# A change to a kernel

A Trainium2 kernel in raw Bass. Each change is traced through the code before it is run; then its result is given, and at the end why.

## The inputs

The reference program's inputs, by name, type and shape:

~~~text
x: float32 [8, 56, 128]
ctx_1024: float32 [8, 1500, 128]
g_xattn: float32 [1]
g_ffn: float32 [1]
L0_xattn_w_q: float32 [128, 1024]
L0_xattn_w_k: float32 [128, 1024]
L0_xattn_w_v: float32 [128, 1024]
L0_xattn_w_o: float32 [1024, 128]
L0_ffn_router_w: float32 [128, 14]
L0_ffn_rms_w: float32 [14, 128]
L0_ffn_w1: float32 [14, 128, 256]
L0_ffn_w2: float32 [14, 256, 128]
L0_ffn_rms_w_s: float32 [2, 128]
L0_ffn_w1_s: float32 [2, 128, 256]
L0_ffn_w2_s: float32 [2, 256, 128]
~~~

## The kernel

This version passes the check below. Parts that the changes do not touch are left out, as marked.

~~~python
from contextlib import ExitStack
import concourse.bass as bass
from concourse import mybir
FP32 = mybir.dt.float32
FP32R = mybir.dt.float32r
BF16 = mybir.dt.bfloat16
INT32 = mybir.dt.int32
ACT = mybir.ActivationFunctionType
ALU = mybir.AluOpType
AX = mybir.AxisListType
B, Q, D = 8, 56, 128
KEYS = 1500
HEADS, HEAD = 16, 64
INNER = HEADS * HEAD
ROUTED, SHARED, HIDDEN = 14, 2, 256
EXPERTS = ROUTED + SHARED
TOKENS = B * Q
P = 128
PAIRS = B // 2
ROWS = 2 * Q
SLOT = 64
BANK = 512
KC = 12
KP = KEYS // KC
CHUNKS = INNER // P
GROUPS = HEADS // 4
SCALE = HEAD ** -0.5
MASKED = -10000.0
LN_EPS = 1e-5
RMS_EPS = 1.1920929e-07
GATE_EPS = 1e-9
MASK_FACTOR = 25.0
SCORE_LIMIT = 4900.0
CTX_COLS = KEYS * D // P
GUARD_LIMIT = SCORE_LIMIT ** 2 / (2 * SCALE ** 2 * D * P)
def head_of(group, i):
    return 8 * (group // 2) + 2 * i + group % 2
RING_JOBS = (
    ["A0", "A1"] + [f"K{s}" for s in range(4)] + ["A2", "A3"]
    + [f"K{s}" for s in range(4, 8)] + ["xnT"] + [f"K{s}" for s in range(8, HEADS)]
    + [f"M{g}" for g in range(GROUPS)]
)
for _t in range(PAIRS):
    RING_JOBS += [f"P{_t}.{half}" for half in range(2)]
    RING_JOBS += [f"C{_t}.{bb}.{odd}" for bb in range(2) for odd in range(2)]
RING_BANKS = 4
WARM_PRODUCTS = 38
SPLIT_PRODUCTS = 4
LAST_PRODUCTS = 6
FIRST_PRODUCTS = 6
FOLD_PRODUCTS = 10
WHOLE = [0, 1, 2, EXPERTS - 1]
PARTED = [e for e in range(EXPERTS) if e not in WHOLE]
FULL_SLOTS = 8
PART_SLOTS = 4
SPREAD = 3
GATE_GROUPS = [(3, 4), (4, 5), (5, 7), (7, ROUTED)]
GATE_ROWS = 32
CTX_SLOTS = 4
AHEAD = 6
G_HEAD_STEPS = 4
G_BATCH_STEPS = 1 + HEADS * G_HEAD_STEPS
DVE_MIX = f"C{PAIRS - 1}.0.1"
SPLIT_JOBS = [j for j in RING_JOBS if j[0] in "AP"]
ACT_JOBS = [j for j in RING_JOBS if j in SPLIT_JOBS or (j[0] == "C" and j != DVE_MIX)
            or j in ("K15", "M0", "M1") or (j[0] == "K" and int(j[1:]) % 2 == 0)]
DVE_JOBS = [j for j in RING_JOBS if j in SPLIT_JOBS or j not in ACT_JOBS]
STACK = SLOT + Q
def build(nc, A, out):
    ctx = ExitStack()
    with ctx:
        def sb(name, shape, dt=FP32):
            return ctx.enter_context(nc.sbuf_tensor(name, shape, dt))
        def pb(name, shape, dt=FP32):
            return ctx.enter_context(nc.psum_tensor(name, shape, dt))
        def sem(name):
            return ctx.enter_context(nc.semaphore(name))
        wkq_space = sb("wkq_space", [P, 2 * INNER])
        wkq = wkq_space[:, :].rearrange("p (n w c d) -> p n w c d", n=2, w=2, c=CHUNKS // 2)
        wvo_space = sb("wvo", [P, 2 * INNER])
        wvo = wvo_space[:, :].rearrange("p (w c d) -> p w c d", w=2, c=CHUNKS)
        wvT, wo = wvo[:, 0, :, :], wvo[:, 1, :, :]
        A_hi = sb("A_hi", [P, HEADS, D], FP32R)
        A_lo = sb("A_lo", [P, HEADS, D], FP32R)
        M = wkq_space[:, :].rearrange("p (h d) -> p h d", h=HEADS)
# ... lines 86 to 88 left out
        xnT = sb("xnT", [P, B, SLOT])
        ctx_head_space = sb("ctx_head", [P, B * D])
        ctx_head = ctx_head_space[0:STACK, :].rearrange("p (b d) -> p b d", b=B)
        ctx_headT = sb("ctx_headT", [P, B * Q])
# ... lines 93 to 109 left out
        mask = sb("mask", [P, Q], BF16)
        ident_mask = sb("ident_mask", [P, P], BF16)
# ... lines 112 to 119 left out
        columns = sb("columns", [P, EXPERTS + ROUTED + 2])
# ... lines 121 to 139 left out
        def first_weights(e):
            if e < SHARED or e in (6, 7):
                stage, place = stage_pair, e % 2
            elif e < 6:
                stage, place = first_stages[0], e - SHARED
            else:
                stage, place = first_stages[e // 4 - 1], e % 4
            return stage[:, place * HIDDEN:(place + 1) * HIDDEN]
        def second_weights(e):
            stage, place = second_stages[PARTED.index(e) // 4], PARTED.index(e) % 4
            return stage[:, place * HIDDEN:(place + 1) * HIDDEN]
# ... lines 151 to 155 left out
        half = sb("half", [ROWS, PAIRS])
# ... lines 157 to 180 left out
        def lay(space, at, rows, n):
            return space[0:rows, at:at + n]
# ... lines 183 to 199 left out
        attn_all = lay(mix_space, 0, ROWS, PAIRS * D).rearrange("p (t d) -> p t d", t=PAIRS)
        def parts(space, n):
            return [space[:, s * 2 * TOKENS:(s + 1) * 2 * TOKENS].rearrange("p (c n) -> p c n", c=2)
                    for s in range(n)]
# ... lines 204 to 208 left out
        def hidden(e):
            return hidden_slots[:, e % FULL_SLOTS, :, :]
        def hidden_part(slots, e):
            return slots[PARTED.index(e) % PART_SLOTS]
# ... lines 213 to 215 left out
        gates_dram = nc.dram_tensor("gates_dram", [ROUTED, TOKENS], FP32, kind="Internal").ap()
        g_attn_dram = nc.dram_tensor("g_attn_dram", [TOKENS, D], FP32, kind="Internal").ap()
        ring = pb("ring", [P, RING_BANKS, BANK])
        score_ps = pb("score_ps", [P, 2, BANK])
        attn_ps = pb("attn_ps", [P, BANK])
        misc_ps = pb("misc_ps", [P, BANK])
# ... lines 222 to 226 left out
        def logit_col(t):
            return first_tiles + t * ROUTED
# ... lines 229 to 234 left out
        names = """wvo_loaded x_loaded ctx_head_loaded ctx_headT_loaded columns_loaded
# ... lines 236 to 238 left out
            ring_filled act_drained dve_drained vector_steps
            ln1_var_ready ln1_rstd_ready xn_ready tanh_ready
            scores_ready shifted_ready exp_ready probs_ready attn_done x1_ready
            squares_done guard_max_ready guard_rows_ready guard_ready
            probs_zero ctx_hi_ready ctx_lo_ready
            warm_ready table_loaded h_base_ready h_scale_ready g_h_scale_ready g_h_ready g_moment_steps
            g_hT_filled g_hT_hi_ready g_hT_ready ratio_square_ready
# ... lines 246 to 254 left out
            g_probT_filled g_probT_ready g_mix_filled g_mix_ready g_out_filled g_vector_steps
            g_stored g_loaded g_x1_ready""".split()
        S = {n: sem(n) for n in names}
        wkq_loaded = [sem(f"wkq_loaded{n}") for n in range(2)]
        ctx_loaded = [sem(f"ctx_loaded{n}") for n in range(B // 2)]
        w1_loaded = [sem(f"w1_loaded{n}") for n in range(3)]
        w2_loaded = [sem(f"w2_loaded{n}") for n in range(3)]
        gates_loaded = [sem(f"gates_loaded{n}") for n in range(len(GATE_GROUPS))]
        def bank_of(job):
            return RING_JOBS.index(job) % RING_BANKS
        def evacuated(job):
            if job in DVE_JOBS:
                return S["dve_drained"], DVE_JOBS.index(job) + 1
            return S["act_drained"], ACT_JOBS.index(job) + 1
        def wait_bank_free(pe, job):
            n = RING_JOBS.index(job)
            if n >= RING_BANKS:
                pe.wait_ge(*evacuated(RING_JOBS[n - RING_BANKS]))
        def wait_filled(eng, job):
            eng.wait_ge(S["ring_filled"], RING_JOBS.index(job) + 1)
        def bank(job, cols=BANK, rows=P):
            return ring[0:rows, bank_of(job), 0:cols]
        def evacuation(job):
            kind = job.rstrip("0123456789.")
            if kind == "xnT":
                return [xnT[:, :, 0:Q]], bank(job, TOKENS).rearrange("p (b q) -> p b q", b=B)
            if kind in "AM":
                g = int(job[1:])
                return ([dst[:, 4 * g:4 * g + 4, :] for dst in {"A": (A_hi, A_lo), "M": (M,)}[kind]],
                        bank(job).rearrange("p (c d) -> p c d", c=4))
            if kind == "K":
                return [keyproj[:, int(job[1:]), :]], bank(job, B * Q)
            if kind == "P":
                g = int(job.split(".")[1])
                src = bank(job, rows=STACK).rearrange("p (c b s) -> p c b s", c=4, b=2)[:, :, :, 0:Q]
                return [dst[:, 4 * g:4 * g + 4, :].rearrange("p c (b q) -> p c b q", b=2)
                        for dst in (probs_hi, probs_lo)], src
            bb, odd = int(job.split(".")[1]), int(job.split(".")[2])
            return ([mixT[:, :, :].rearrange("p (c o) n -> p c o n", o=2)[:, :, odd, bb * Q:bb * Q + Q]],
                    bank(job, 8 * Q).rearrange("p (c q) -> p c q", c=8))
        block = ctx.enter_context(nc.Block())
        @block.sync
        def _(sp):
            def context(n):
                batches = slice(2 * n, 2 * n + 2)
                slots = slice(2 * n % CTX_SLOTS, 2 * n % CTX_SLOTS + 2)
                if 2 * n >= CTX_SLOTS:
                    sp.wait_ge(S["squares_done"], GROUPS + 2 * n + 2 - CTX_SLOTS)
                sp.dma_start(ctx_all[:, slots, :],
                             A["ctx_1024"][batches, :, :].rearrange("b k d -> b (k d)")
                             .rearrange("b (p c) -> p b c", p=P)).then_inc(ctx_loaded[n], 16)
            sp.dma_start(wkq[:, 0, :, :, :], A["wkq"][:, 0, :, :, :]).then_inc(wkq_loaded[0], 16)
            sp.dma_start(ctx_headT[:, :], A["ctx_headT"]).then_inc(S["ctx_headT_loaded"], 16)
            sp.dma_start(x_rows[:, :, :], A["x_rows"]).then_inc(S["x_loaded"], 16)
            sp.dma_start(wkq[:, 1, :, :, :], A["wkq"][:, 1, :, :, :]).then_inc(wkq_loaded[1], 16)
            sp.dma_start(columns[:, :], A["columns"]).then_inc(S["columns_loaded"], 16)
            sp.dma_start(ctx_head[:, :, :], A["ctx_head"]).then_inc(S["ctx_head_loaded"], 16)
            sp.dma_start(stage_pair[:, :], A["w1_shared"].rearrange("p e f -> p (e f)"))\
                .then_inc(S["w1_shared_loaded"], 16)
            sp.dma_start(wvo[:, :, :, :], A["wvo"]).then_inc(S["wvo_loaded"], 16)
            def first_four(n):
                e = (2, 8, 12)[n] - SHARED
                sp.dma_start(first_stages[n][:, :],
                             A["w1"][:, e:e + 4, :].rearrange("p e f -> p (e f)"))\
                    .then_inc(w1_loaded[n], 16)
            def second_four(n):
                e = PARTED[4 * n] - SHARED
                sp.dma_start(second_stages[n][:, :],
                             A["w2"][:, e:e + 4, :, :].rearrange("p e c d -> p (e c d)"))\
                    .then_inc(w2_loaded[n], 16)
            first_four(0)
            context(0)
            sp.wait_ge(S["ctx_lo_ready"], 1)
            first_four(1)
            sp.wait_ge(S["w1_scaled_ready"], SHARED)
            sp.dma_start(stage_pair[:, :], A["w1"][:, 6 - SHARED:8 - SHARED, :].rearrange("p e f -> p (e f)"))\
                .then_inc(S["w1_pair_loaded"], 16)
            context(1)
            sp.dma_start(w2_whole[:, 0:SHARED, :, :], A["w2_shared"]).then_inc(S["w2_shared_loaded"], 16)
            for n in (2, 3):
                sp.dma_start(w2_whole[:, n, :, :], A["w2"][:, WHOLE[n] - SHARED, :, :])\
                    .then_inc(S["w2_whole_loaded"], 16)
            wait_filled(sp, "M3")
            first_four(2)
            second_four(0)
            context(2)
            sp.wait_ge(S["w1_scaled_ready"], 12)
            second_four(1)
            context(3)
            sp.wait_ge(S["w1_scaled_ready"], EXPERTS)
            second_four(2)
            sp.wait_ge(S["gatesT_ready"], 1)
            sp.dma_start(gates_dram, gatesT).then_inc(S["gates_stored"], 16)
            sp.wait_ge(S["gates_stored"], 16)
            for n, (a, z) in enumerate(GATE_GROUPS):
                sp.dma_start(gate_tiles[:, a - SPREAD:z - SPREAD, :], gates_dram[a:z, :].partition_broadcast(P))\
                    .then_inc(gates_loaded[n], 16)
            for n, cols in enumerate(halves):
                sp.wait_ge(S["result_ready"], n + 1)
                sp.dma_start(out[:, cols], result[:, cols]).then_inc(S["stored"], 16)
            sp.wait_ge(S["stored"], 16 * len(halves))
        @block.gpsimd
        def _(pool):
# ... lines 358 to 410 left out
            def split_w2(experts):
                for e in experts:
                    n = PARTED.index(e)
                    weights = second_weights(e).rearrange("p (c d) -> p c d", c=2)
                    pool.wait_ge(w2_loaded[n // 4], 16)
                    nc.gpsimd.tensor_copy(w2_hi[:, n, :, :], weights)\
                        .then_inc(S["w2_hi_ready"], 1)
                    pool.wait_ge(S["w2_hi_ready"], n + 1)
                    nc.gpsimd.tensor_tensor(w2_lo[:, n, :, :], weights,
                                            w2_hi[:, n, :, :].bitcast(FP32), ALU.subtract)\
                        .then_inc(S["w2_split_ready"], 1)
            def second_scale(t):
                pool.wait_ge(S["h_base_ready"], t + 1)
                nc.gpsimd.tensor_tensor(h_scale[:, t:t + 1], h_base[:, t:t + 1],
                                        minus_half[:, 0:1], ALU.pow)\
                    .then_inc(S["h_scale_ready"], 1)
# ... lines 427 to 454 left out
            nc.gpsimd.tensor_tensor(ratio[:, :], ratio_square[:, :], half[:, :], ALU.pow)\
                .then_inc(S["ratio_ready"], 1)
            wait_filled(pool, "K15")
            rounded, remainder = (ident[0:2 * GATE_ROWS, k * GATE_ROWS:k * GATE_ROWS + SPREAD].unsqueeze(2)
                                  .to_broadcast([2 * GATE_ROWS, SPREAD, P]) for k in range(2))
# ... lines 460 to 466 left out
        def _(pe):
            pe.wait_ge(S["warm_ready"], 1)
            def keep_warm(products, dst):
                for _n in range(products):
                    nc.tensor.matmul(dst, warm[:, :], warm[:, :], start=True, stop=True)
            keep_warm(WARM_PRODUCTS, misc_ps[:, 0:P])
            pe.wait_ge(S["ident_ready"], 1)
            def fold(n, kind, left, right):
                groups = (2 * n, 2 * n + 1)
                for g in groups:
                    wait_bank_free(pe, f"{kind}{g}")
                for i in range(4):
                    for g in groups:
                        rows = slice(HEAD * (g % 2), HEAD * (g % 2) + HEAD)
                        c = head_of(g, i) // 2
                        last = nc.tensor.matmul(ring[:, bank_of(f"{kind}{g}"), i * D:(i + 1) * D],
                                                left(rows, c), right(rows, c), start=True, stop=True)
                        if i == 3:
                            last.then_inc(S["ring_filled"], 1)
            def fold_last_keys():
                pe.wait_ge(wkq_loaded[1], 16)
                fold(1, "A", lambda rows, c: wkq[rows, 1, 0, c - 4, :],
                     lambda rows, c: wkq[rows, 1, 1, c - 4, :])
            def fold_values(n):
                if n == 0:
                    pe.wait_ge(S["wvo_loaded"], 16)
                fold(n, "M", lambda rows, c: wvT[rows, c, :], lambda rows, c: wo[rows, c, :])
            pe.wait_ge(wkq_loaded[0], 16)
            for g in range(2):
                for i in range(4):
                    rows = slice(HEAD * g, HEAD * g + HEAD)
                    c = head_of(g, i) // 2
                    last = nc.tensor.matmul(ring[:, bank_of(f"A{g}"), i * D:(i + 1) * D],
                                            wkq[rows, 0, 0, c, :], wkq[rows, 0, 1, c, :],
                                            start=True, stop=True)
                last.then_inc(S["ring_filled"], 1)
            keep_warm(FOLD_PRODUCTS, misc_ps[:, 0:P])
            def project_keys(s):
                job = f"K{s}"
                if s % 4 == 0:
                    pe.wait_ge(*evacuated(f"A{s // 4}"))
                if s == 0:
                    pe.wait_ge(S["ctx_headT_hi_ready"], 1)
                    pe.wait_ge(S["ctx_headT_lo_ready"], 1)
                wait_bank_free(pe, job)
                sums = ring[:, bank_of(job), 0:B * Q]
                nc.tensor.matmul(sums, A_hi[:, s, :], ctx_headT_hi[:, :], start=True, stop=False)
                nc.tensor.matmul(sums, A_hi[:, s, :], ctx_headT_lo[:, :], start=False, stop=False)
                nc.tensor.matmul(sums, A_lo[:, s, :], ctx_headT_hi[:, :], start=False, stop=True)\
                    .then_inc(S["ring_filled"], 1)
            for s in range(4):
                project_keys(s)
            fold_last_keys()
            for s in range(4, 8):
                project_keys(s)
            pe.wait_ge(S["xn_ready"], 1)
            wait_bank_free(pe, "xnT")
            for t in range(PAIRS):
                last = nc.tensor.transpose(ring[:, bank_of("xnT"), t * ROWS:(t + 1) * ROWS],
                                           xn_rows[:, t, :], ident[0:ROWS, 0:ROWS])
            last.then_inc(S["ring_filled"], 1)
            def scores(t, half):
                if t:
                    pe.wait_ge(S["shifted_ready"], 2 * (t - 1) + half + 1)
                for bb in range(2):
                    nc.tensor.matmul(score_ps[bb * SLOT:(bb + 1) * SLOT, half, 0:8 * Q],
                                     ident_mask[:, bb * SLOT:(bb + 1) * SLOT],
                                     mask[:, :].unsqueeze(1).to_broadcast([P, 8, Q]),
                                     start=True, stop=False)
                for bb in range(2):
                    b = 2 * t + bb
                    last = nc.tensor.matmul(
                        score_ps[bb * SLOT:(bb + 1) * SLOT, half, 0:8 * Q],
                        xnT[:, b, :], keyproj[:, 8 * half:8 * half + 8, b * Q:(b + 1) * Q],
                        start=False, stop=True)
                last.then_inc(S["scores_ready"], 1)
            for s in range(8, 10):
                project_keys(s)
            pe.wait_ge(*evacuated("xnT"))
            pe.wait_ge(S["causal_ready"], 1)
            for s in (6, 7):
                pe.wait_ge(*evacuated(f"K{s}"))
            scores(0, 0)
            for s in range(10, HEADS):
                project_keys(s)
            def transpose_probs(t):
                for half in range(2):
                    pe.wait_ge(S["probs_ready"], 2 * t + half + 1)
                    job = f"P{t}.{half}"
                    wait_bank_free(pe, job)
                    for i in range(4):
                        h = 8 * half + 2 * i
                        last = nc.tensor.transpose(
                            ring[:, bank_of(job), i * P:(i + 1) * P],
                            probs[:, t % 2, h:h + 2, :].rearrange("p h s -> p (h s)"), ident[:, :])
                    last.then_inc(S["ring_filled"], 1)
                    if t == 0:
                        keep_warm(FIRST_PRODUCTS, attn_ps[:, 0:P])
            def mix_context(t, bb):
                cols = slice(bb * Q, (bb + 1) * Q)
                for n, (weights, moving) in enumerate(((ctx_hi, probs_hi), (ctx_lo, probs_hi),
                                                       (ctx_hi, probs_lo))):
                    for half in range(2):
                        if bb == 0 and n == 0:
                            pe.wait_ge(S["act_drained"], ACT_JOBS.index(f"P{t}.{half}") + 1)
                        if bb == 0 and n == 2:
                            pe.wait_ge(S["dve_drained"], DVE_JOBS.index(f"P{t}.{half}") + 1)
                    for odd in range(2):
                        job = f"C{t}.{bb}.{odd}"
# ... lines 576 to 581 left out
                        if n == 2:
                            last.then_inc(S["ring_filled"], 1)
            def transpose_guard():
                pe.wait_ge(S["guard_max_ready"], 1)
                for k in range(2):
                    last = nc.tensor.transpose(guard_rows[:, k * P:(k + 1) * P],
                                               guard_max[:, k:k + 1], ident[:, :])
                last.then_inc(S["guard_rows_ready"], 1)
            def attention_out(t, parities=range(2)):
                if t == 0:
                    pe.wait_ge(*evacuated("M3"))
                    pe.wait_ge(*evacuated("M1"))
                else:
                    pe.wait_ge(S["x1_ready"], t)
# ... lines 596 to 604 left out
            def transpose_rows(part, filled):
                tiles, cols, sums = h_parts[part]
                for t in tiles:
                    last = nc.tensor.transpose(sums[:, t * ROWS:(t + 1) * ROWS], h_rows[:, t, :],
                                               ident[0:ROWS, 0:ROWS])
                last.then_inc(filled, 1)
# ... lines 611 to 681 left out
            def router_logits(part):
                pe.wait_ge(S["hT_full_ready"], part + 1)
                for t in h_parts[part][0]:
                    last = nc.tensor.matmul(misc_ps[0:ROWS, logit_col(t):logit_col(t + 1)],
                                            hT[:, t * ROWS:(t + 1) * ROWS], router_w[:, :],
                                            start=True, stop=True)
                return last
            def hidden_products(e, cols=slice(0, TOKENS)):
                pe.wait_ge(S["w1_scaled_ready"], e + 1)
                for c in range(2):
                    hi, lo = (w[:, e, c * P:(c + 1) * P] for w in (w1_hi, w1_lo))
                    sums = ring[:, 2 * (e % 2) + c, cols]
                    nc.tensor.matmul(sums, hi, hT_hi[:, cols], start=True, stop=False)
                    nc.tensor.matmul(sums, hi, hT_lo[:, cols], start=False, stop=False)
                    last = nc.tensor.matmul(sums, lo, hT_hi[:, cols], start=False, stop=True)
                return last
            def next_hidden(e):
                pe.wait_ge(S["hidden_ready"], e - 1)
                hidden_products(e).then_inc(S["hidden_filled"], 1)
            def output_whole(e, sums, cols=slice(0, TOKENS)):
                if e < SHARED:
                    pe.wait_ge(S["w2_shared_scaled"], 1)
                    pe.wait_ge(S["hidden_ready"], e + 1)
                else:
                    pe.wait_ge(S["w2_whole_loaded"], 32)
                    pe.wait_ge(S["hidden_gated"], e - SHARED + 1)
                for c in range(2):
                    last = nc.tensor.matmul(sums, w2_whole[:, WHOLE.index(e), c, :],
                                            hidden(e)[:, c, cols], start=(e in (0, EXPERTS - 1) and c == 0),
                                            stop=(e == EXPERTS - 1 and c == 1))
                return last
# ... lines 713 to 754 left out
            def spread_gates(n):
                nc.tensor.matmul(gate_banks[n], spread[:, n, :], gates_parts, start=True, stop=True)\
                    .then_inc(S["gate_spread"], 1)
# ... lines 758 to 772 left out
                output_whole(EXPERTS - 1, last_sums[n], cols).then_inc(S["half_done"], 1)
        @block.scalar
        def _(act):
            act.wait_ge(S["warm_ready"], 1)
            nc.scalar.activation(table_probe[:, :], warm[0:1, 0:1], ACT.Exp)\
                .then_inc(S["table_loaded"], 1)
            def evacuate_own(jobs):
                for job in jobs:
                    if job in ACT_JOBS:
                        dst, src = evacuation(job)
                        wait_filled(act, job)
                        nc.scalar.activation(dst[0], src, ACT.Copy).then_inc(S["act_drained"], 1)
            def square_sum(n, column, src):
                if n:
                    act.wait_ge(S["squares_done"], n)
                rows, cols = src.shape[0], src.shape[1]
                nc.scalar.activation(square_junk[0:rows, 0:cols], src, ACT.Square,
                                     accum_out=guard_parts[0:rows, column:column + 1])\
                    .then_inc(S["squares_done"], 1)
            def context_squares(batches):
                for b in batches:
                    act.wait_ge(ctx_loaded[b // 2], 16)
                    square_sum(GROUPS + b, GROUPS + b, ctx_all[:, b % CTX_SLOTS, :])
            def softmax_exp(t, half):
                p = probs[:, t % 2, 8 * half:8 * half + 8, 0:Q]
                act.wait_ge(S["shifted_ready"], 2 * t + half + 1)
                nc.scalar.activation(p, p, ACT.Exp, scale=SCALE).then_inc(S["exp_ready"], 1)
            act.wait_ge(S["ctx_headT_loaded"], 16)
            nc.scalar.activation(ctx_headT_hi[:, :], ctx_headT[:, :], ACT.Copy)\
                .then_inc(S["ctx_headT_hi_ready"], 1)
            evacuate_own(["A0", "A1", "K0", "K2", "A2", "A3"])
            def fold_squares(g):
                act.wait_ge(*evacuated(f"A{g}"))
                square_sum(g, g, A_hi[:, 4 * g:4 * g + 4, :].rearrange("p h d -> p (h d)")
                           .bitcast(FP32))
            evacuate_own(["K4"])
            fold_squares(0)
            evacuate_own(["K6"])
            fold_squares(1)
            evacuate_own(["K8"])
            fold_squares(2)
            fold_squares(3)
            evacuate_own(["K10"])
            context_squares([0])
            evacuate_own(["K12"])
            softmax_exp(0, 0)
            evacuate_own(["K14", "K15", "M0", "M1"])
            act.wait_ge(S["columns_loaded"], 16)
            act.wait_ge(S["table_loaded"], 1)
            nc.scalar.activation(tanh_col[:, :], gate_col[:, :], ACT.Tanh).then_inc(S["tanh_ready"], 1)
            softmax_exp(0, 1)
            for t in range(PAIRS):
                evacuate_own([f"P{t}.{half}" for half in range(2)])
                if t == 0:
# ... lines 827 to 834 left out
            def round_rows(part, filled, ready):
                _tiles, cols, sums = h_parts[part]
                act.wait_ge(filled, part + 1)
                nc.scalar.activation(hT_hi[:, cols], sums[:, cols], ACT.Copy).then_inc(ready, 1)
            round_rows(0, S["hT_filled"], S["hT_hi_ready"])
            act.wait_ge(S["guard_ready"], 1)
# ... lines 841 to 878 left out
            def copy_rows(part):
                _tiles, cols, sums = h_parts[part]
                act.wait_ge(S["hT_ready"], part + 1)
                nc.scalar.activation(hT[:, cols], sums[:, cols], ACT.Copy)\
                    .then_inc(S["hT_full_ready"], 1)
# ... lines 884 to 890 left out
            def silu(e):
                act.wait_ge(S["hidden_filled"], e + 1)
                if e >= FULL_SLOTS:
                    act.wait_ge(S["expert_done"], e - FULL_SLOTS + 1)
                nc.scalar.activation(hidden(e), ring[:, 2 * (e % 2):2 * (e % 2) + 2, 0:TOKENS],
                                     ACT.Silu).then_inc(S["hidden_ready"], 1)
            def round_hidden(e):
                n = PARTED.index(e)
                act.wait_ge(S["hidden_gated"], e - SHARED + 1)
                if n >= PART_SLOTS:
                    act.wait_ge(S["expert_done"], PARTED[n - PART_SLOTS] + 1)
                nc.scalar.activation(hidden_part(hi_slots, e), hidden(e), ACT.Copy)\
                    .then_inc(S["hidden_hi_ready"], 1)
# ... lines 904 to 913 left out
            act.wait_ge(S["gatesT_filled"], 1)
            nc.scalar.activation(gates_parts, gatesT_ps, ACT.Copy).then_inc(S["gates_hi_ready"], 1)
            act.wait_ge(S["w2_split_ready"], 8)
            nc.scalar.activation(gatesT, gatesT_ps[0:ROUTED, :], ACT.Copy)\
# ... lines 918 to 929 left out
        def _(dve):
            steps = [0]
            def then_wait(instruction):
                steps[0] += 1
                instruction.then_inc(S["vector_steps"], 1)
                dve.wait_ge(S["vector_steps"], steps[0])
            def evacuate_own(jobs):
                for job in jobs:
                    if job in DVE_JOBS:
                        dst, src = evacuation(job)
                        if job in SPLIT_JOBS:
                            dve.wait_ge(S["act_drained"], ACT_JOBS.index(job) + 1)
                            nc.vector.tensor_tensor(dst[1], src, dst[0].bitcast(FP32), ALU.subtract)\
                                .then_inc(S["dve_drained"], 1)
                        else:
                            wait_filled(dve, job)
                            nc.vector.tensor_copy(dst[0], src).then_inc(S["dve_drained"], 1)
            def moments(rows):
                for t in range(PAIRS):
                    last = nc.vector.bn_stats(ln_stats[:, t, :], rows[:, t, :])
                then_wait(last)
                for t in range(PAIRS):
                    last = nc.vector.bn_aggr(ln_mv[:, t, :], ln_stats[:, t, :])
                then_wait(last)
            nc.vector.memset(warm[:, :], 0.0).then_inc(S["warm_ready"], 1)
            dve.wait_ge(S["ctx_headT_hi_ready"], 1)
            nc.vector.tensor_tensor(ctx_headT_lo[:, :], ctx_headT[:, :],
                                    ctx_headT_hi[:, :].bitcast(FP32), ALU.subtract)\
                .then_inc(S["ctx_headT_lo_ready"], 1)
            evacuate_own(["A0"])
            dve.wait_ge(S["x_loaded"], 16)
            moments(x_rows)
            nc.vector.tensor_scalar(ln_var[:, :], ln_mv[:, :, 1], LN_EPS, None, ALU.add)\
                .then_inc(S["ln1_var_ready"], 1)
            evacuate_own(["A1", "K1", "K3"])
            dve.wait_ge(S["ln1_rstd_ready"], 1)
            for t in range(PAIRS):
                last = nc.vector.tensor_scalar(xn_rows[:, t, :], x_rows[:, t, :], ln_mv[:, t, 0:1],
# ... lines 968 to 971 left out
            def half_heads(half):
                return slice(8 * half, 8 * half + 8)
            def per_head(column, half):
                return column[:, half_heads(half)].unsqueeze(2).to_broadcast([P, 8, Q])
            def softmax_shift(t, halves=(0, 1)):
                sums = [score_ps[:, half, 0:8 * Q].rearrange("p (h k) -> p h k", h=8)
                        for half in range(2)]
                for half in halves:
                    dve.wait_ge(S["scores_ready"], 2 * t + half + 1)
                    last = nc.vector.tensor_reduce(row_max[:, half_heads(half)], sums[half], AX.X,
                                                   ALU.max)
                then_wait(last)
                if t >= 2:
                    dve.wait_ge(S["ring_filled"], RING_JOBS.index(f"P{t - 2}.1") + 1)
                for half in halves:
                    nc.vector.tensor_tensor(probs[:, t % 2, half_heads(half), 0:Q], sums[half],
                                            per_head(row_max, half), ALU.subtract)\
                        .then_inc(S["shifted_ready"], 1)
            def softmax_normalise(t, halves=(0, 1)):
                for half in halves:
                    dve.wait_ge(S["exp_ready"], 2 * t + half + 1)
                    last = nc.vector.tensor_reduce(row_sum[:, half_heads(half)],
                                                   probs[:, t % 2, half_heads(half), 0:Q], AX.X, ALU.add)
                then_wait(last)
                heads = slice(8 * halves[0], 8 * halves[-1] + 8)
                then_wait(nc.vector.reciprocal(row_inv[:, heads], row_sum[:, heads]))
                for half in halves:
                    p = probs[:, t % 2, half_heads(half), 0:Q]
                    nc.vector.tensor_tensor(p, p, per_head(row_inv, half), ALU.mult)\
                        .then_inc(S["probs_ready"], 1)
            def first_residual(t):
                dve.wait_ge(S["attn_done"], t + 1)
                nc.vector.scalar_tensor_tensor(out=x1[:, t, :], in0=attn_ps[0:ROWS, 0:D],
                                               scalar=tanh_col[0:ROWS, 0:1], in1=x_rows[:, t, :],
                                               op0=ALU.mult, op1=ALU.add)\
                    .then_inc(S["x1_ready"], 1)
            def second_moments(tiles, after_step=then_wait):
                for t in tiles:
                    last = nc.vector.bn_stats(ln_stats[:, t, :], x1[:, t, :])
                after_step(last)
                for t in tiles:
                    last = nc.vector.bn_aggr(ln_mv[:, t, :], ln_stats[:, t, :])
                after_step(last)
                cols = slice(tiles[0], tiles[-1] + 1)
                return nc.vector.tensor_scalar(h_base[:, cols], ln_mv[:, cols, 1],
                                               1.0 + RMS_EPS, LN_EPS * RMS_EPS, ALU.mult, ALU.add)
            def normalised(t):
                return nc.vector.tensor_scalar(h_rows[:, t, :], x1[:, t, :], ln_mv[:, t, 0:1],
                                               h_scale[:, t:t + 1], ALU.subtract, ALU.mult)
            def subtract_hi(part, hi_ready, ready):
                _tiles, cols, sums = h_parts[part]
                dve.wait_ge(hi_ready, part + 1)
                nc.vector.tensor_tensor(hT_lo[:, cols], sums[:, cols], hT_hi[:, cols].bitcast(FP32),
                                        ALU.subtract).then_inc(ready, 1)
            evacuate_own(["A2", "A3", "K5", "K7", "xnT", "K9"])
            softmax_shift(0, [0])
            evacuate_own(["K11", "K13"])
            softmax_normalise(0, [0])
            softmax_shift(0, [1])
            softmax_normalise(0, [1])
# ... lines 1032 to 1112 left out
                def g_then_wait(instruction):
                    g_steps[0] += 1
                    instruction.then_inc(S["g_moment_steps"], 1)
                    dve.wait_ge(S["g_moment_steps"], g_steps[0])
# ... lines 1117 to 1132 left out
            def wide(col):
                return col[:, :].unsqueeze(2).to_broadcast([ROWS, PAIRS, ROUTED])
# ... lines 1135 to 1192 left out
            def subtract_hidden(e):
                n = PARTED.index(e)
                dve.wait_ge(S["hidden_hi_ready"], n + 1)
                if n >= PART_SLOTS:
                    dve.wait_ge(S["expert_done"], PARTED[n - PART_SLOTS] + 1)
                nc.vector.tensor_tensor(hidden_part(lo_slots, e), hidden(e),
                                        hidden_part(hi_slots, e).bitcast(FP32), ALU.subtract)\
                    .then_inc(S["hidden_lo_ready"], 1)
# ... lines 1201 to 1213 left out
def layouts(inputs):
    import numpy as np
    def by_head(w):
        return w.reshape(D, CHUNKS, P).transpose(2, 1, 0)
    def by_chunk(w):
        return w.reshape(CHUNKS, P, D).transpose(1, 0, 2)
    def by_expert(w1):
        return w1.transpose(1, 0, 2)
    def by_expert_chunk(w2):
        return w2.reshape(-1, 2, P, D).transpose(2, 0, 1, 3)
    i = {name: np.asarray(a) for name, a in inputs.items()}
    head = i["ctx_1024"][:, :Q, :]
    rows = head.transpose(1, 0, 2)
    wk, wq = (by_head(i[f"L0_xattn_w_{w}"]).reshape(P, 2, CHUNKS // 2, D) for w in "kq")
    gates = np.concatenate([i["g_xattn"], i["g_ffn"]])
    return {
        "ctx_1024": i["ctx_1024"],
# ... lines 1231 to 1242 left out
def kernel(**inputs):
# ... lines 1244 to 1249 left out
    for name, a in layouts(inputs).items():
        a = _np.ascontiguousarray(a)
        arrays[f"in_{name}_dram"] = a
        args[name] = nc.dram_tensor(f"in_{name}_dram", a.shape, _mybir.dt.from_np(a.dtype),
                                    kind="ExternalInput").ap()
    out = nc.dram_tensor("out_0_dram", (D, TOKENS), _mybir.dt.float32, kind="ExternalOutput").ap()
# ... lines 1256 to 1259 left out
~~~

## The check

Each version is built for the chip and then run in the instruction-level simulator with its race detector on. The run must end, and the outputs must be finite and agree with the reference within bounds. A version can fail by a data race, a semaphore race, a deadlock, NaN or inf, wrong values, a read of memory that it has not written, or a refusal by the build. The simulator fills memory that was never written with NaN and refuses most reads of bytes that still belong to an earlier tile.

## Change 1, to the kernel above

~~~diff
--- before.py
+++ after.py
@@ -35,20 +35,22 @@
 GUARD_LIMIT = SCORE_LIMIT ** 2 / (2 * SCALE ** 2 * D * P)
 def head_of(group, i):
     return 8 * (group // 2) + 2 * i + group % 2
+KEY_PIECES = [(0, 1), (1, 4), (4, CHUNKS)]
+KEY_ORDER = [0, 4, 1, 2, 3, 5] + list(range(6, HEADS))
 RING_JOBS = (
-    ["A0", "A1"] + [f"K{s}" for s in range(4)] + ["A2", "A3"]
-    + [f"K{s}" for s in range(4, 8)] + ["xnT"] + [f"K{s}" for s in range(8, HEADS)]
+    ["A0", "A1"] + [f"K{s}" for s in KEY_ORDER[0:6]] + ["A2", "A3"]
+    + [f"K{s}" for s in range(6, 10)] + ["xnT"] + [f"K{s}" for s in range(10, HEADS)]
     + [f"M{g}" for g in range(GROUPS)]
 )
 for _t in range(PAIRS):
     RING_JOBS += [f"P{_t}.{half}" for half in range(2)]
     RING_JOBS += [f"C{_t}.{bb}.{odd}" for bb in range(2) for odd in range(2)]
 RING_BANKS = 4
-WARM_PRODUCTS = 38
+WARM_PRODUCTS = 28
 SPLIT_PRODUCTS = 4
 LAST_PRODUCTS = 6
 FIRST_PRODUCTS = 6
-FOLD_PRODUCTS = 10
+FOLD_PRODUCTS = 8
 WHOLE = [0, 1, 2, EXPERTS - 1]
 PARTED = [e for e in range(EXPERTS) if e not in WHOLE]
 FULL_SLOTS = 8
@@ -63,7 +65,7 @@
 DVE_MIX = f"C{PAIRS - 1}.0.1"
 SPLIT_JOBS = [j for j in RING_JOBS if j[0] in "AP"]
 ACT_JOBS = [j for j in RING_JOBS if j in SPLIT_JOBS or (j[0] == "C" and j != DVE_MIX)
-            or j in ("K15", "M0", "M1") or (j[0] == "K" and int(j[1:]) % 2 == 0)]
+            or j in ("K15", "M0", "M1") or (j[0] == "K" and KEY_ORDER.index(int(j[1:])) % 2 == 0)]
 DVE_JOBS = [j for j in RING_JOBS if j in SPLIT_JOBS or j not in ACT_JOBS]
 STACK = SLOT + Q
 def build(nc, A, out):
@@ -76,7 +78,7 @@
         def sem(name):
             return ctx.enter_context(nc.semaphore(name))
         wkq_space = sb("wkq_space", [P, 2 * INNER])
-        wkq = wkq_space[:, :].rearrange("p (n w c d) -> p n w c d", n=2, w=2, c=CHUNKS // 2)
+        wkq = wkq_space[:, :].rearrange("p (c w d) -> p c w d", c=CHUNKS, w=2)
         wvo_space = sb("wvo", [P, 2 * INNER])
         wvo = wvo_space[:, :].rearrange("p (w c d) -> p w c d", w=2, c=CHUNKS)
         wvT, wo = wvo[:, 0, :, :], wvo[:, 1, :, :]
@@ -239,6 +241,7 @@
             ring_filled act_drained dve_drained vector_steps
             ln1_var_ready ln1_rstd_ready xn_ready tanh_ready
             scores_ready shifted_ready exp_ready probs_ready attn_done x1_ready
+            first_filled first_hi_ready first_lo_ready
             squares_done guard_max_ready guard_rows_ready guard_ready
             probs_zero ctx_hi_ready ctx_lo_ready
             warm_ready table_loaded h_base_ready h_scale_ready g_h_scale_ready g_h_ready g_moment_steps
@@ -255,7 +258,7 @@
             g_probT_filled g_probT_ready g_mix_filled g_mix_ready g_out_filled g_vector_steps
             g_stored g_loaded g_x1_ready""".split()
         S = {n: sem(n) for n in names}
-        wkq_loaded = [sem(f"wkq_loaded{n}") for n in range(2)]
+        wkq_loaded = [sem(f"wkq_loaded{n}") for n in range(len(KEY_PIECES))]
         ctx_loaded = [sem(f"ctx_loaded{n}") for n in range(B // 2)]
         w1_loaded = [sem(f"w1_loaded{n}") for n in range(3)]
         w2_loaded = [sem(f"w2_loaded{n}") for n in range(3)]
@@ -274,10 +277,17 @@
             eng.wait_ge(S["ring_filled"], RING_JOBS.index(job) + 1)
         def bank(job, cols=BANK, rows=P):
             return ring[0:rows, bank_of(job), 0:cols]
+        first_fold = score_ps[:, :, 0:D]
+        def first_factors(space):
+            return space[:, 0:8, :].rearrange("p (g i) d -> p g i d", g=2)[:, :, 0, :]
         def evacuation(job):
             kind = job.rstrip("0123456789.")
             if kind == "xnT":
                 return [xnT[:, :, 0:Q]], bank(job, TOKENS).rearrange("p (b q) -> p b q", b=B)
+            if job in ("A0", "A1"):
+                g = int(job[1:])
+                return ([dst[:, 4 * g + 1:4 * g + 4, :] for dst in (A_hi, A_lo)],
+                        bank(job)[:, D:4 * D].rearrange("p (c d) -> p c d", c=3))
             if kind in "AM":
                 g = int(job[1:])
                 return ([dst[:, 4 * g:4 * g + 4, :] for dst in {"A": (A_hi, A_lo), "M": (M,)}[kind]],
@@ -303,10 +313,13 @@
                 sp.dma_start(ctx_all[:, slots, :],
                              A["ctx_1024"][batches, :, :].rearrange("b k d -> b (k d)")
                              .rearrange("b (p c) -> p b c", p=P)).then_inc(ctx_loaded[n], 16)
-            sp.dma_start(wkq[:, 0, :, :, :], A["wkq"][:, 0, :, :, :]).then_inc(wkq_loaded[0], 16)
-            sp.dma_start(ctx_headT[:, :], A["ctx_headT"]).then_inc(S["ctx_headT_loaded"], 16)
+            def keys_and_queries(n):
+                a, z = KEY_PIECES[n]
+                sp.dma_start(wkq[:, a:z, :, :], A["wkq"][:, a:z, :, :]).then_inc(wkq_loaded[n], 16)
+            for n in range(2):
+                keys_and_queries(n)
             sp.dma_start(x_rows[:, :, :], A["x_rows"]).then_inc(S["x_loaded"], 16)
-            sp.dma_start(wkq[:, 1, :, :, :], A["wkq"][:, 1, :, :, :]).then_inc(wkq_loaded[1], 16)
+            keys_and_queries(2)
             sp.dma_start(columns[:, :], A["columns"]).then_inc(S["columns_loaded"], 16)
             sp.dma_start(ctx_head[:, :, :], A["ctx_head"]).then_inc(S["ctx_head_loaded"], 16)
             sp.dma_start(stage_pair[:, :], A["w1_shared"].rearrange("p e f -> p (e f)"))\
@@ -471,11 +484,11 @@
                     nc.tensor.matmul(dst, warm[:, :], warm[:, :], start=True, stop=True)
             keep_warm(WARM_PRODUCTS, misc_ps[:, 0:P])
             pe.wait_ge(S["ident_ready"], 1)
-            def fold(n, kind, left, right):
+            def fold(kind, n, left, right, heads=range(4)):
                 groups = (2 * n, 2 * n + 1)
                 for g in groups:
                     wait_bank_free(pe, f"{kind}{g}")
-                for i in range(4):
+                for i in heads:
                     for g in groups:
                         rows = slice(HEAD * (g % 2), HEAD * (g % 2) + HEAD)
                         c = head_of(g, i) // 2
@@ -483,29 +496,32 @@
                                                 left(rows, c), right(rows, c), start=True, stop=True)
                         if i == 3:
                             last.then_inc(S["ring_filled"], 1)
-            def fold_last_keys():
-                pe.wait_ge(wkq_loaded[1], 16)
-                fold(1, "A", lambda rows, c: wkq[rows, 1, 0, c - 4, :],
-                     lambda rows, c: wkq[rows, 1, 1, c - 4, :])
+            def key_weights(rows, c):
+                return wkq[rows, c, 0, :]
+            def query_weights(rows, c):
+                return wkq[rows, c, 1, :]
             def fold_values(n):
                 if n == 0:
                     pe.wait_ge(S["wvo_loaded"], 16)
-                fold(n, "M", lambda rows, c: wvT[rows, c, :], lambda rows, c: wo[rows, c, :])
+                fold("M", n, lambda rows, c: wvT[rows, c, :],
+                     lambda rows, c: wo[rows, c, :])
             pe.wait_ge(wkq_loaded[0], 16)
             for g in range(2):
-                for i in range(4):
-                    rows = slice(HEAD * g, HEAD * g + HEAD)
-                    c = head_of(g, i) // 2
-                    last = nc.tensor.matmul(ring[:, bank_of(f"A{g}"), i * D:(i + 1) * D],
-                                            wkq[rows, 0, 0, c, :], wkq[rows, 0, 1, c, :],
-                                            start=True, stop=True)
-                last.then_inc(S["ring_filled"], 1)
-            keep_warm(FOLD_PRODUCTS, misc_ps[:, 0:P])
+                rows = slice(HEAD * g, HEAD * g + HEAD)
+                nc.tensor.matmul(first_fold[:, g, :], key_weights(rows, 0), query_weights(rows, 0),
+                                 start=True, stop=True).then_inc(S["first_filled"], 1)
+            pe.wait_ge(wkq_loaded[1], 16)
+            fold("A", 0, key_weights, query_weights, range(1, 4))
+            def fold_last_keys():
+                pe.wait_ge(wkq_loaded[2], 16)
+                fold("A", 1, key_weights, query_weights)
             def project_keys(s):
                 job = f"K{s}"
-                if s % 4 == 0:
+                if s in (1, 5, 8, 12):
                     pe.wait_ge(*evacuated(f"A{s // 4}"))
                 if s == 0:
+                    pe.wait_ge(S["first_hi_ready"], 1)
+                    pe.wait_ge(S["first_lo_ready"], 1)
                     pe.wait_ge(S["ctx_headT_hi_ready"], 1)
                     pe.wait_ge(S["ctx_headT_lo_ready"], 1)
                 wait_bank_free(pe, job)
@@ -514,10 +530,10 @@
                 nc.tensor.matmul(sums, A_hi[:, s, :], ctx_headT_lo[:, :], start=False, stop=False)
                 nc.tensor.matmul(sums, A_lo[:, s, :], ctx_headT_hi[:, :], start=False, stop=True)\
                     .then_inc(S["ring_filled"], 1)
-            for s in range(4):
+            for s in KEY_ORDER[0:6]:
                 project_keys(s)
             fold_last_keys()
-            for s in range(4, 8):
+            for s in range(6, 10):
                 project_keys(s)
             pe.wait_ge(S["xn_ready"], 1)
             wait_bank_free(pe, "xnT")
@@ -528,11 +544,9 @@
             def scores(t, half):
                 if t:
                     pe.wait_ge(S["shifted_ready"], 2 * (t - 1) + half + 1)
-                for bb in range(2):
-                    nc.tensor.matmul(score_ps[bb * SLOT:(bb + 1) * SLOT, half, 0:8 * Q],
-                                     ident_mask[:, bb * SLOT:(bb + 1) * SLOT],
-                                     mask[:, :].unsqueeze(1).to_broadcast([P, 8, Q]),
-                                     start=True, stop=False)
+                nc.tensor.matmul(score_ps[:, half, 0:8 * Q], ident_mask[:, :],
+                                 mask[:, :].unsqueeze(1).to_broadcast([P, 8, Q]),
+                                 start=True, stop=False)
                 for bb in range(2):
                     b = 2 * t + bb
                     last = nc.tensor.matmul(
@@ -540,14 +554,14 @@
                         xnT[:, b, :], keyproj[:, 8 * half:8 * half + 8, b * Q:(b + 1) * Q],
                         start=False, stop=True)
                 last.then_inc(S["scores_ready"], 1)
-            for s in range(8, 10):
+            for s in range(10, 12):
                 project_keys(s)
             pe.wait_ge(*evacuated("xnT"))
             pe.wait_ge(S["causal_ready"], 1)
             for s in (6, 7):
                 pe.wait_ge(*evacuated(f"K{s}"))
             scores(0, 0)
-            for s in range(10, HEADS):
+            for s in range(12, HEADS):
                 project_keys(s)
             def transpose_probs(t):
                 for half in range(2):
@@ -773,6 +787,7 @@
                 output_whole(EXPERTS - 1, last_sums[n], cols).then_inc(S["half_done"], 1)
         @block.scalar
         def _(act):
+            act.dma_start(ctx_headT[:, :], A["ctx_headT"]).then_inc(S["ctx_headT_loaded"], 16)
             act.wait_ge(S["warm_ready"], 1)
             nc.scalar.activation(table_probe[:, :], warm[0:1, 0:1], ACT.Exp)\
                 .then_inc(S["table_loaded"], 1)
@@ -800,26 +815,28 @@
             act.wait_ge(S["ctx_headT_loaded"], 16)
             nc.scalar.activation(ctx_headT_hi[:, :], ctx_headT[:, :], ACT.Copy)\
                 .then_inc(S["ctx_headT_hi_ready"], 1)
-            evacuate_own(["A0", "A1", "K0", "K2", "A2", "A3"])
+            act.wait_ge(S["first_filled"], 2)
+            nc.scalar.activation(first_factors(A_hi), first_fold, ACT.Copy)\
+                .then_inc(S["first_hi_ready"], 1)
+            evacuate_own(["A0", "A1", "K0", "K1", "K3"])
             def fold_squares(g):
                 act.wait_ge(*evacuated(f"A{g}"))
                 square_sum(g, g, A_hi[:, 4 * g:4 * g + 4, :].rearrange("p h d -> p (h d)")
                            .bitcast(FP32))
-            evacuate_own(["K4"])
             fold_squares(0)
-            evacuate_own(["K6"])
+            evacuate_own(["A2", "A3", "K6"])
             fold_squares(1)
             evacuate_own(["K8"])
             fold_squares(2)
+            evacuate_own(["K10"])
             fold_squares(3)
-            evacuate_own(["K10"])
-            context_squares([0])
             evacuate_own(["K12"])
             softmax_exp(0, 0)
             evacuate_own(["K14", "K15", "M0", "M1"])
             act.wait_ge(S["columns_loaded"], 16)
             act.wait_ge(S["table_loaded"], 1)
             nc.scalar.activation(tanh_col[:, :], gate_col[:, :], ACT.Tanh).then_inc(S["tanh_ready"], 1)
+            context_squares([0])
             softmax_exp(0, 1)
             for t in range(PAIRS):
                 evacuate_own([f"P{t}.{half}" for half in range(2)])
@@ -956,12 +973,15 @@
             nc.vector.tensor_tensor(ctx_headT_lo[:, :], ctx_headT[:, :],
                                     ctx_headT_hi[:, :].bitcast(FP32), ALU.subtract)\
                 .then_inc(S["ctx_headT_lo_ready"], 1)
-            evacuate_own(["A0"])
+            dve.wait_ge(S["first_hi_ready"], 1)
+            nc.vector.tensor_tensor(first_factors(A_lo), first_fold, first_factors(A_hi).bitcast(FP32),
+                                    ALU.subtract).then_inc(S["first_lo_ready"], 1)
+            evacuate_own(["A0", "A1"])
             dve.wait_ge(S["x_loaded"], 16)
             moments(x_rows)
             nc.vector.tensor_scalar(ln_var[:, :], ln_mv[:, :, 1], LN_EPS, None, ALU.add)\
                 .then_inc(S["ln1_var_ready"], 1)
-            evacuate_own(["A1", "K1", "K3"])
+            evacuate_own(["K4", "K2"])
             dve.wait_ge(S["ln1_rstd_ready"], 1)
             for t in range(PAIRS):
                 last = nc.vector.tensor_scalar(xn_rows[:, t, :], x_rows[:, t, :], ln_mv[:, t, 0:1],
@@ -1023,9 +1043,9 @@
                 dve.wait_ge(hi_ready, part + 1)
                 nc.vector.tensor_tensor(hT_lo[:, cols], sums[:, cols], hT_hi[:, cols].bitcast(FP32),
                                         ALU.subtract).then_inc(ready, 1)
-            evacuate_own(["A2", "A3", "K5", "K7", "xnT", "K9"])
+            evacuate_own(["K5", "A2", "A3", "K7", "K9", "xnT", "K11"])
             softmax_shift(0, [0])
-            evacuate_own(["K11", "K13"])
+            evacuate_own(["K13"])
             softmax_normalise(0, [0])
             softmax_shift(0, [1])
             softmax_normalise(0, [1])
@@ -1224,7 +1244,7 @@
     i = {name: np.asarray(a) for name, a in inputs.items()}
     head = i["ctx_1024"][:, :Q, :]
     rows = head.transpose(1, 0, 2)
-    wk, wq = (by_head(i[f"L0_xattn_w_{w}"]).reshape(P, 2, CHUNKS // 2, D) for w in "kq")
+    wk, wq = (by_head(i[f"L0_xattn_w_{w}"]) for w in "kq")
     gates = np.concatenate([i["g_xattn"], i["g_ffn"]])
     return {
         "ctx_1024": i["ctx_1024"],
~~~

### Trace

1. Hunks in order.
- `KEY_PIECES`, `KEY_ORDER`; `RING_JOBS` reordered; warm counts.
- `ACT_JOBS`: K jobs split by position in `KEY_ORDER`.
- `wkq` viewed as [P, 8, 2, D].
- Semaphores `first_filled`, `first_hi_ready`, `first_lo_ready`; three `wkq_loaded`.
- `first_fold` = `score_ps[:, :, 0:D]`; `first_factors` = slots 0 and 4; A0/A1 evacuate three heads.
- SP loads `wkq` in three pieces; its `ctx_headT` load goes.
- `fold` takes `heads`; chunk 0 folds into `first_fold`; one `keep_warm` goes.
- `project_keys` waits; PE order of K jobs.
- `scores`: one mask matmul over 128 partitions.
- ACT: `ctx_headT` DMA, `first_fold` copy, new evacuation order, `context_squares([0])` later.
- DVE: `first_fold` subtract, new evacuation order.
- `layouts`: reshape of `wk`, `wq` dropped.

2. Ring positions (bank = index mod 4): A0 0, A1 1, K0 2, K4 3, K1 4, K2 5, K3 6, K5 7, A2 8, A3 9, K6 10, K7 11, K8 12, K9 13, xnT 14, K10 15, K11 16, K12 17, K13 18, K14 19, K15 20, M0 21. PE issues fold(0), K0 K4 K1 K2 K3 K5, fold(1), K6-K9, xnT, K10, K11, scores(0,0), K12-K15. The Trainium skill, "PSUM — Partial Sum Buffer", states that matmuls start and complete in program order, so `ring_filled` counts in list order. Inside `fold`, `i == 3` increments for the lower group and then the higher, also with `range(1, 4)`.

3. Do the counters match the evacuation order? `KEY_ORDER` positions: K0 0, K4 1, K1 2, K2 3, K3 4, K5 5, and s for s ≥ 6. `ACT_JOBS`: A0, A1, K0, K1, K3, A2, A3, K6, K8, K10, K12, K14, K15, M0, M1. The ACT calls give exactly this sequence. `DVE_JOBS`: A0, A1, K4, K2, K5, A2, A3, K7, K9, xnT, K11, K13. The DVE calls give A0 A1 | K4 K2 | K5 A2 A3 K7 K9 xnT K11 | K13, identical.

4. Weights. `c = head_of(g, i) // 2` is i for g = 0, 1 and 4 + i for g = 2, 3. `first_fold` uses c = 0 (piece (0,1), `wkq_loaded[0]`), fold(0) uses c = 1..3 (piece (1,4), `wkq_loaded[1]`), fold(1) uses c = 4..7 (`wkq_loaded[2]`). Each piece has its own semaphore, waited at 16. The line that joins `wk` and `wq` into "wkq" is left out; `by_head` now yields [P, 8, D]. The verdict does not rest on it.

5. Who writes each `A_hi`/`A_lo` slot? `first_factors`: slot 4g + 0 for g = 0, 1, shape [P, 2, D], matching `first_fold` [P, 2, D]. A0 writes slots 1-3, A1 5-7, from bank columns 128:512, which i = 1..3 fill; columns 0:128 are unread. Readers:
- K0, K4: `first_hi_ready` and `first_lo_ready` waits at s = 0.
- K1-K3: `evacuated("A0")` at s = 1, DVE count 1, itself behind `act_drained` ≥ 1.
- K5-K7: s = 5 waits A1. K8-K11: s = 8 waits A2. K12-K15: s = 12 waits A3.
- `fold_squares(0)` reads slots 0-3 on ACT after `dve_drained` ≥ 1; DVE passed `first_hi_ready` ≥ 1 before it issued the A0 subtract, so slot 0 is complete. Slot 4 likewise for `fold_squares(1)`.

6. Can `first_fold` collide in PSUM? The two matmuls use rows 0:64 and 64:128 and write banks 0 and 1 of `score_ps`, one bank per row tile. ACT reads after `first_filled` ≥ 2; both increments come from PE. DVE reads after `first_hi_ready`, so the readers never overlap; it has one PSUM input and one SBUF input. The next writer is scores(0,0), after PE's `first_lo_ready` wait. In fold(0), banks 0 and 1 alternate by row tile; `wait_bank_free` has n < 4 and nothing wrote those banks earlier. ACT reads bank 0 at `ring_filled` ≥ 1, when only bank 1's last matmul can remain.

7. Deadlock? PE waits run against the other engines:
- K1 (4) needs DVE A0; K2 (5) DVE A1; K3 (6) ACT K0; K5 (7) DVE K4. DVE reaches K4 after `x_loaded` and `moments`, which need no PE work.
- fold(1) needs K1 (ACT) and K2 (DVE). DVE does K2 before `ln1_rstd_ready`.
- ACT: K3 needs fill 7, `fold_squares(0)` needs DVE A0, A2 needs fill 9.
- K6 (10) needs K3; K7 (11) needs DVE K5, which follows the `xn_rows` step. That step needs `ln1_rstd_ready`; its producer is left out, and `ln1_var_ready` is raised before K4.
- K8 (12) DVE A2; K9 (13) DVE A3; xnT (14) ACT K6; K10 (15) DVE K7; K11 (16) ACT K8.
- scores(0,0) needs DVE xnT, K6, K7. K12 (17) needs K9, K13 (18) xnT, K14 (19) ACT K10.
- K15 (20) needs DVE K11, done before `softmax_shift(0, [0])`.
- ACT: K12 (fill 18), then `shifted_ready` ≥ 1; DVE: K11 (fill 17), then `scores_ready` ≥ 1, K13 (fill 19), `exp_ready` ≥ 1. Every wait points to earlier work; no cycle.

8. scores(0,0) reads `keyproj` 0-7. K6 is ACT count 8, after K0, K1, K3; K7 is DVE count 8, after K4, K2, K5. A count of 8 requires eight completed increments, so all are covered.

9. The merged mask matmul. `lhsT` is `ident_mask[:, :]` [128,128] bf16; the output is 128 partitions × 448 fp32, within one bank. Output partition m takes column m of `ident_mask`, as the two old matmuls did with columns 0:64 and 64:128. `start=True` clears the bits of the bank on four quadrants, including those `first_fold` set, then sets columns 0:448; both score matmuls accumulate there. Values are unchanged. It shares the row tile with the score matmuls (K = 128).

10. `context_squares([0])` moved. `squares_done` stays in sequence: folds n = 0..3, then n = 4, each waiting `squares_done` ≥ n. It needs `ctx_loaded[0]`, issued by SP behind no wait. SP's `squares_done` ≥ 6 wait in `context(2)` follows `wait_filled(sp, "M3")`, and ACT's path to batch 0 squares needs only M1 filled and `columns_loaded`.

11. The ACT-issued DMA. The Trainium skill, "DMA: Bandwidth & Descriptors", names ACT as an HWDGE queue; the copy is fp32 to fp32, no cast. ACT waits `ctx_headT_loaded` ≥ 16 before reading; DVE reads after `ctx_headT_hi_ready`. The semaphore has one DMA.

12. Removed blocks. The dropped `keep_warm(FOLD_PRODUCTS, ...)` carried no wait. The old `s % 4 == 0` waits are replaced per step 5. `M` aliases `wkq_space`: M0 is written after `ring_filled` ≥ 22, long after A3's increment (10), the last `wkq` reader, and after all three loads were waited by PE.

13. Weighing. No fault shows in the printed lines. The riskiest new access is the reuse of `score_ps` by `first_fold`, closed by `pe.wait_ge(S["first_lo_ready"], 1)` ahead of scores(0,0). Remaining exposure: the unseen "wkq" stacking line (wrong values or a shape refusal), the unseen late PE and Pool order, and four more semaphores. A pass is expected.

Verdict before the run: it passes the check (chance of passing: 80 in 100).

### Result

The version passed the check.

## Why change 1 passed

A near version failed with a data race:

~~~text
PsumBankConflict: PSUM bank conflict (core 0): PE WRITE(attn_ps) and the earlier PE WRITE(attn_ps) both use PSUM bank 6, partitions 0-31, and nothing orders them: the earlier instruction is PE instruction #29 and engine PE is only synchronized with PE instructions through #0. PSUM collision: two Tensor Engine matmuls from different row tiles (stationary operands at SBUF partitions 0 and 64, tiling mode 64x128) write the same PSUM bank quadrant (partitions 0-127 and 0-127) without ordering. The PE array runs different row tiles of one tiling mode concurrently; on trn2 this is NRT error 1004 (PSUM_COLLISION) at 4 or more fp32 columns per matmul and silently wrong sums at 1-2 columns.
[cut]
~~~

From that version to this one (the hunks that bear on the fault; 6 others are left out):

~~~diff
--- before.py
+++ after.py
@@ -275,12 +278,15 @@
         def bank(job, cols=BANK, rows=P):
             return ring[0:rows, bank_of(job), 0:cols]
-        first_fold = attn_ps[:, 0:2 * D].rearrange("p (c d) -> p c d", c=2)
+        first_fold = score_ps[:, :, 0:D]
+        def first_factors(space):
+            return space[:, 0:8, :].rearrange("p (g i) d -> p g i d", g=2)[:, :, 0, :]
         def evacuation(job):
             kind = job.rstrip("0123456789.")
             if kind == "xnT":
                 return [xnT[:, :, 0:Q]], bank(job, TOKENS).rearrange("p (b q) -> p b q", b=B)
-            if job == "A0":
-                return ([dst[:, 2:4, :] for dst in (A_hi, A_lo)],
-                        bank(job)[:, 2 * D:4 * D].rearrange("p (c d) -> p c d", c=2))
+            if job in ("A0", "A1"):
+                g = int(job[1:])
+                return ([dst[:, 4 * g + 1:4 * g + 4, :] for dst in (A_hi, A_lo)],
+                        bank(job)[:, D:4 * D].rearrange("p (c d) -> p c d", c=3))
             if kind in "AM":
                 g = int(job[1:])
@@ -479,16 +485,15 @@
             keep_warm(WARM_PRODUCTS, misc_ps[:, 0:P])
             pe.wait_ge(S["ident_ready"], 1)
-            def fold_head(sums, h, left, right):
-                rows = slice(HEAD * (h % 2), HEAD * (h % 2) + HEAD)
-                return nc.tensor.matmul(sums, left(rows, h // 2), right(rows, h // 2),
-                                        start=True, stop=True)
-            def fold(kind, groups, left, right):
+            def fold(kind, n, left, right, heads=range(4)):
+                groups = (2 * n, 2 * n + 1)
                 for g in groups:
                     wait_bank_free(pe, f"{kind}{g}")
-                for pair in zip((0, 2, 1, 3), (1, 3, 0, 2)):
-                    for g, i in zip(groups, pair):
-                        last = fold_head(ring[:, bank_of(f"{kind}{g}"), i * D:(i + 1) * D], 4 * g + i,
-                                         left, right)
-                        if (g, i) in ((groups[0], 3), (groups[-1], 2)):
+                for i in heads:
+                    for g in groups:
+                        rows = slice(HEAD * (g % 2), HEAD * (g % 2) + HEAD)
+                        c = head_of(g, i) // 2
+                        last = nc.tensor.matmul(ring[:, bank_of(f"{kind}{g}"), i * D:(i + 1) * D],
+                                                left(rows, c), right(rows, c), start=True, stop=True)
+                        if i == 3:
                             last.then_inc(S["ring_filled"], 1)
             def key_weights(rows, c):
@@ -499,30 +504,19 @@
                 if n == 0:
                     pe.wait_ge(S["wvo_loaded"], 16)
-                fold("M", (2 * n, 2 * n + 1), lambda rows, c: wvT[rows, c, :],
+                fold("M", n, lambda rows, c: wvT[rows, c, :],
                      lambda rows, c: wo[rows, c, :])
             pe.wait_ge(wkq_loaded[0], 16)
-            for h in range(2):
-                last = fold_head(first_fold[:, h, :], h, key_weights, query_weights)
-            last.then_inc(S["first_filled"], 1)
+            for g in range(2):
+                rows = slice(HEAD * g, HEAD * g + HEAD)
+                nc.tensor.matmul(first_fold[:, g, :], key_weights(rows, 0), query_weights(rows, 0),
+                                 start=True, stop=True).then_inc(S["first_filled"], 1)
             pe.wait_ge(wkq_loaded[1], 16)
-            for h in range(2, 4):
-                last = fold_head(ring[:, bank_of("A0"), h * D:(h + 1) * D], h, key_weights, query_weights)
-            last.then_inc(S["ring_filled"], 1)
-            keep_warm(FOLD_PRODUCTS, misc_ps[:, 0:P])
-            def fold_second_keys():
+            fold("A", 0, key_weights, query_weights, range(1, 4))
+            def fold_last_keys():
                 pe.wait_ge(wkq_loaded[2], 16)
-                wait_bank_free(pe, "A1")
-                for h in range(4, 8):
-                    last = fold_head(ring[:, bank_of("A1"), (h - 4) * D:(h - 3) * D], h,
-                                     key_weights, query_weights)
-                last.then_inc(S["ring_filled"], 1)
-            def fold_last_keys():
-                pe.wait_ge(wkq_loaded[3], 16)
-                fold("A", (2, 3), key_weights, query_weights)
+                fold("A", 1, key_weights, query_weights)
             def project_keys(s):
                 job = f"K{s}"
-                if s == 2:
-                    pe.wait_ge(*evacuated("A0"))
-                if s in (4, 8, 12):
+                if s in (1, 5, 8, 12):
                     pe.wait_ge(*evacuated(f"A{s // 4}"))
                 if s == 0:
~~~

The place most open to a break is the new early fold. It issues two matmuls back to back, with `rows = slice(HEAD * g, HEAD * g + HEAD)`, so the stationary operands start at partitions 0 and 64: two row tiles, no wait between them.

The deciding rule is in the message and in the Trainium skill, "PSUM — Partial Sum Buffer", which agree: different row tiles of one tiling mode must not write the same bank and quadrant without ordering.

The near version had `first_fold = attn_ps[:, 0:2 * D]`, so both products went to columns 0:128 and 128:256 of one bank. `attn_ps` follows four `ring` banks and two `score_ps` banks, which fits bank 6. If the near version also had `WARM_PRODUCTS = 28` (that hunk is not printed), #29 is likely the first of that pair. Disjoint columns do not protect.

This version has `first_fold = score_ps[:, :, 0:D]`, and `first_fold[:, g, :]` gives each row tile its own bank. `fold` does the same: rows follow `g % 2` and the bank follows `bank_of(f"{kind}{g}")`. The near version's `fold_head` took rows from `h % 2`, which likely put both row tiles into one `ring` bank as well (not run). The later reuse of `score_ps` by `scores(0, 0)` sits behind `pe.wait_ge(S["first_lo_ready"], 1)`. The simulator pass settles nothing about the chip.

The trace in hindsight. The forecast was right. Step 6 decided it: rows 0:64 and 64:128 write "one bank per row tile". Step 13 ranked the later reuse of `score_ps` as the riskiest access; the near version's run points to the two row-tile writes instead.

One sentence was wrong: step 4 says of the left-out "wkq" line that the verdict does not rest on it, while a pass needs that line to fit the new shape, and step 13 lists it as exposure. Recounted: K6 is ACT count 8, K7 is DVE count 8, M0 needs fill 22.

Step 4 rested on the left-out line that joins `wk` and `wq`, step 7 on the left-out producer of `ln1_rstd_ready`. The pass settles, for the simulator, the stacking, the late PE and Pool order and the added semaphores.

To carry over. When a change adds or regroups matmuls whose stationary operands start at different partitions (here 0 and 64), work out the PSUM bank of each output. Writes from different row tiles of one tiling mode need different banks or quadrants, or a wait or an explicit drain; separate columns of one bank and program order on PE are not enough.
